# A change to a kernel

A Trainium2 kernel in raw Bass. Each change is traced through the code before it is run; then its result is given, and at the end why.

## The inputs

From the reference program:

~~~python
kernel_name = 'mk_audio_tower_d1_tok_aud1d768_r4_2fd6ad'
~~~

The reference program's inputs, by name, type and shape:

~~~text
x: float32 [64, 4000]
L0_tok_conv_w0: float32 [128, 1, 10]
L0_tok_ln_g0: float32 [128]
L0_tok_ln_b0: float32 [128]
L0_tok_conv_w1: float32 [128, 128, 3]
L0_tok_ln_g1: float32 [128]
L0_tok_ln_b1: float32 [128]
L0_tok_conv_w2: float32 [128, 128, 3]
L0_tok_ln_g2: float32 [128]
L0_tok_ln_b2: float32 [128]
L0_tok_conv_w3: float32 [128, 128, 3]
L0_tok_ln_g3: float32 [128]
L0_tok_ln_b3: float32 [128]
L0_tok_conv_w4: float32 [128, 128, 3]
L0_tok_ln_g4: float32 [128]
L0_tok_ln_b4: float32 [128]
L0_tok_conv_w5: float32 [128, 128, 2]
L0_tok_ln_g5: float32 [128]
L0_tok_ln_b5: float32 [128]
L0_tok_conv_w6: float32 [128, 128, 2]
L0_tok_ln_g6: float32 [128]
L0_tok_ln_b6: float32 [128]
L0_tok_fln_g: float32 [128]
L0_tok_fln_b: float32 [128]
L0_tok_proj_w: float32 [128, 192]
L0_tok_proj_b: float32 [192]
L0_attn_Wq: float32 [192, 192]
L0_attn_bq: float32 [192]
L0_attn_Wk: float32 [192, 192]
L0_attn_bk: float32 [192]
L0_attn_Wv: float32 [192, 192]
L0_attn_bv: float32 [192]
L0_attn_Wo: float32 [192, 192]
L0_attn_bo: float32 [192]
L0_ffn_router_w: float32 [192, 8]
L0_ffn_w_gate: float32 [8, 192, 192]
L0_ffn_w_up: float32 [8, 192, 192]
L0_ffn_w_down: float32 [8, 192, 192]
L0_ffn_ws_gate: float32 [192, 768]
L0_ffn_ws_up: float32 [192, 768]
L0_ffn_ws_down: float32 [768, 192]
L0_ffn_sg_w: float32 [192, 1]
L0_ffn_sg_b: float32 [1]
~~~

## The kernel

This version passes the check below. Parts that the changes do not touch are left out, as marked.

~~~python
from contextlib import ExitStack
from typing import NamedTuple
import concourse.bass as bass
import numpy as np
from concourse import mybir
F32 = mybir.dt.float32
BF16 = mybir.dt.bfloat16
ALU = mybir.AluOpType
ACT = mybir.ActivationFunctionType
AX = mybir.AxisListType
P = 128
CLIPS, SAMPLES, FRAMES = 64, 4000, 12
TAPS0, STRIDE0 = 10, 5
HALF_START = 1920
HALF_SAMPLES = 2005
CHUNK = 20
CHUNK_SAMPLES = STRIDE0 * (CHUNK - 1) + TAPS0
CHUNK_STEP = STRIDE0 * CHUNK
ITERS = 10
RING0, RING1, STEP2 = 40, 20, 10
BATCH_T = 8
TAPS = {1: 3, 2: 3, 3: 3, 4: 3, 5: 2, 6: 2}
TILES = {3: 49, 4: 24, 5: 12, 6: 6}
BLOCK0 = {1: 0, 2: 3, 3: 6, 4: 9, 5: 12, 6: 14}
BLOCKS, EARLY_BLOCKS = 16, 6
EPS = 1e-5
E, HEADS, HD = 192, 12, 16
TOK = CLIPS * FRAMES
TT, NT = 96, 8
FT, NF = 128, 6
HALF = TOK // 2
EXPERTS = 8
HC, ROUTED_HC = 18, 12
SLOTS = [(1, 0, 4, 0), (2, 4, 4, 1), (1, 4, 4, 0), (2, 8, 2, 1),
         (1, 8, 4, 0), (1, 12, 4, 0), (2, 0, 4, 0), (1, 16, 4, 0)]
NS = len(SLOTS)
C1_SLOT = [0, 2, 4, 5, 7]
C2_FIRST, C2_MID, C2_LAST = 6, 1, 3
BANKS = 4
BATCH = {0: 1, 2: 2, 3: 3, 5: 4, 6: 5}
FIRST_SLOTS = [s for s in range(NS) if SLOTS[s][3] == 0]
CH_STAGE, CH_GRAM, CH_QUAD, CH_SPLIT = {0: 2, 3: 3}, {1: 2, 4: 3}, {2: 2, 5: 3}, {4: 2, 7: 3}
CH_RSTD = {2: (2, 0), 3: (2, 1), 5: (3, 0), 6: (3, 1)}
SPLIT_STEPS = 5
CONSTS = 5
TOK_CONSTS = 3
ATT_LOADS = 14
QKV_GROUPS = 16
CHUNK_ORDER = list(range(ROUTED_HC, HC)) + list(range(ROUTED_HC))
DOWN_BLOCKS = ROUTED_HC // 3 * 4 + HC - ROUTED_HC
DOWN = [(list(range(ROUTED_HC, HC)), list(range(DOWN_BLOCKS - (HC - ROUTED_HC), DOWN_BLOCKS)), 2 * (HC - ROUTED_HC))]
for _e in range(EXPERTS):
    _c, _b = 3 * (_e // 2) + _e % 2, 4 * (_e // 2) + 2 * (_e % 2)
    DOWN.append(([_c, _c + 1], [_b, _b + 1], 2 * (HC - ROUTED_HC) + 2 * (_c + 2)))
def ffn_order():
    out, down = [], 0
    for v in range(2 * HC):
        out.append(("hidden", v))
        if down < len(DOWN) and DOWN[down][2] + 1 <= v:
            out.append(("down", down))
            down += 1
    return out + [("down", d) for d in range(down, len(DOWN))]
FFN_ORDER = ffn_order()
def number(i, s):
    if isinstance(i, int) and i == 0:
        return FIRST_SLOTS.index(s)
    return i * NS + (s - (NS - len(FIRST_SLOTS)))
# ... lines 68 to 80 left out
def group(i, s):
    first = isinstance(i, int) and i == 0
    if first and s not in FIRST_SLOTS:
        return None
    layer, t0, tiles, back = SLOTS[s]
    n = number(i, s)
    used = n - BANKS
    if first:
        used = n - BANKS if n >= BANKS else None
    at = n if first else s + len(FIRST_SLOTS)
    par, bank = at % 2, at % BANKS
    if layer == 1:
        q = t0 // 4
        inputs = [(2 * t - 2) % RING0 for t in range(t0, t0 + 4)]
        if q == 4:
            free = (number(i, C2_FIRST),)
        elif first:
            free = ()
        else:
            free = (number_before(i, C2_FIRST) if q == 0 else number(i, C2_MID if q < 3 else C2_LAST),)
        return Group(n, 1, inputs, RING0, t0, tiles, bank, par, (), used, free, 5 * i + q + 1)
    inputs = [(2 * m - 1) % RING1 for m in range(t0, t0 + tiles)]
    q = (2 * (t0 + tiles - 1) + 1) // 4
    fed = number(i, C1_SLOT[q]) if back == 0 else number_before(i, C1_SLOT[q])
    return Group(n, 2, inputs, RING1, (i - back) * STEP2 + t0, tiles, bank, par, (fed,), used, (), None)
def number_before(i, s):
    if isinstance(i, int):
        return number(i - 1, s)
    return i * NS + (s - (NS - len(FIRST_SLOTS)) - NS)
BEFORE_TAIL = len(FIRST_SLOTS) + NS * (ITERS - 1)
# ... lines 111 to 115 left out
    for it in range(ITERS):
# ... lines 117 to 150 left out
TAIL = tail()
GROUPS = BEFORE_TAIL + len(TAIL)
def back(i, s, d):
    if isinstance(i, int) and i == 0:
        at = FIRST_SLOTS.index(s) - d
        return group(0, FIRST_SLOTS[at]) if at >= 0 else None
    z = (s - d) % NS
    if z <= s:
        return group(i, z)
    if isinstance(i, int):
        return group(i - 1, z)
    g = group(i, z)
    less = lambda v: None if v is None else v - NS
    return g._replace(n=number_before(i, z), fed=tuple(map(less, g.fed)), bank_free=less(g.bank_free),
                      out_free=tuple(map(less, g.out_free)),
                      out=g.out - STEP2 if g.layer == 2 else g.out)
def audio_tower(nc: bass.Bass, x, conv_w, w0_rows, pick_term, shift, columns, ident, ident_b, proj, proj_b, wq, wk, wv, wo,
                router, gate, up, down, clip_rows, clip_mask, head_rows, rank, out):
    with ExitStack() as ctx:
        def sb(name, shape, dt=F32):
            return ctx.enter_context(nc.sbuf_tensor(name, shape, dt))
        def sem(name):
            return ctx.enter_context(nc.semaphore(name))
        shared = sb("shared", [P, DOWN_BLOCKS * E])
        wd_sb = shared[:, :].rearrange("p (b e) -> p b e", e=E)
        cw = shared[:, 0:BLOCKS * P].rearrange("p (k c) -> p k c", c=P)
        x_sb = shared[:, BLOCKS * P:BLOCKS * P + HALF_SAMPLES]
        cmean = sb("cmean", [P, BLOCKS])
        w0 = sb("w0", [P, P])
        w0mean = sb("w0mean", [P, 1])
        w0rest = sb("w0rest", [P, P])
        w0term = sb("w0term", [P, 3, P], BF16)
        w0_stack = sb("w0_stack", [P, P], BF16)
        pick_sb = sb("pick_sb", [P, 3])
        w0T = sb("w0T", [P, TAPS0])
        gram = sb("gram", [TAPS0, TAPS0])
        shift_sb = sb("shift_sb", [TAPS0, 2 * CHUNK_STEP])
        gband = sb("gband", [CHUNK_SAMPLES, CHUNK * TAPS0])
        col = sb("col", [P, 16])
        id_f = sb("id_f", [P, P])
        id_b = sb("id_b", [P, P], BF16)
        neg_half, eps = sb("neg_half", [P, CHUNK]), sb("eps", [P, 4])
        stage = sb("stage", [P, 2, CHUNK_SAMPLES])
        stageT = sb("stageT", [CHUNK_SAMPLES, P])
        quad = sb("quad", [P, CHUNK, TAPS0])
        var0 = sb("var0", [P, CHUNK])
        vare0 = sb("vare0", [P, CHUNK])
        rstd0 = sb("rstd0", [P, CHUNK])
        xs = sb("xs", [P, CHUNK, TAPS0])
# ... lines 200 to 214 left out
        proj_sb, proj_b_sb, ones = sb("proj_sb", [P, E]), sb("proj_b_sb", [1, E]), sb("ones", [1, TT])
# ... lines 216 to 239 left out
        small = sb("small", [P, 8, NF])
        silu = sq[:, :, 0:HALF]
        ps = ctx.enter_context(nc.psum_tensor("ps", [P, 8, 512], F32))
        prod = [ps[:, b, :] for b in range(BANKS)]
        turn = ps[:, 4, :]
        c0_ps = ps[:, 5:7, :]
        chunk_ps = ps[:, 7, 0:CHUNK * TAPS0]
        term_ps = ps[:, 7, :].bitcast(BF16)[:, 512:]
        setup_ps = ps[:, 7, :]
        x_in, w0_in, cw_in, cw2_in, col_in = (sem(n) for n in ("x_in", "w0_in", "cw_in", "cw2_in", "col_in"))
        consts = sem("consts")
        w0_step = sem("w0_step")
        w0_turned, gram_made, gband_made, gband_ready = (
            sem(n) for n in ("w0_turned", "gram_made", "gband_made", "gband_ready"))
        cmean_step, cw_ready = sem("cmean_step"), sem("cw_ready")
        staged, stage_turned, stage_copied, gram_x = (
            sem(n) for n in ("staged", "stage_turned", "stage_copied", "gram_x"))
        quad_made, var0_made, vare0_made, rstd0_made, split_step = (
            sem(n) for n in ("quad_made", "var0_made", "vare0_made", "rstd0_made", "split_step"))
        terms_turned, terms_copied, conv0_done, act0_done = (
            sem(n) for n in ("terms_turned", "terms_copied", "conv0_done", "act0_done"))
# ... lines 261 to 282 left out
        def window(c):
            s = stage[:, c, :]
            return bass.AP(tensor=s.tensor, offset=s.offset, ap=[list(s.ap[0]), [STRIDE0, CHUNK], [1, TAPS0]])
        def tiles(buf, first, n):
            return buf[:, bass.ds(first * P, n * P)] if not isinstance(first, int) else buf[:, first * P:(first + n) * P]
        def wait(eng, s, value):
            if not isinstance(value, int) or value > 0:
                eng.wait_ge(s, value)
        def qkv_copy(g, copy):
            b = (4 + g) % 8
            if g < 12:
                dst, t = (qT if g < 6 else kT), g % 2
                return copy(dst[:, (g % 6) // 2, HALF * t:HALF * t + HALF], ps[:, b, 0:HALF])
            return copy(vext[:, 2 * (g - 12):2 * (g - 12) + 2, :, 0:HD],
                        ps[0:TT, b, 0:2 * E].rearrange("p (a h d) -> p a h d", h=HEADS, d=HD))
        moved = nc.dram_tensor("moved", (TOK, E), F32).ap()
        W0_SPLIT = 10
        block = ctx.enter_context(nc.Block())
        @block.sync
        def _(sp):
            for h in range(2):
                sp.dma_start(x_sb[64 * h:64 * h + 64, :],
                             x[:, HALF_START * h:HALF_START * h + HALF_SAMPLES]).then_inc(x_in, 16)
            for t, src in ((w0, w0_rows), (pick_sb, pick_term), (shift_sb, shift), (id_f, ident), (id_b, ident_b)):
                sp.dma_start(t[:, :], src).then_inc(w0_in, 16)
            sp.dma_start(col[:, :], columns).then_inc(col_in, 16)
            sp.dma_start(cw[:, 0:EARLY_BLOCKS, :], conv_w[:, 0:EARLY_BLOCKS, :]).then_inc(cw_in, 16)
            sp.dma_start(cw[:, EARLY_BLOCKS:, :], conv_w[:, EARLY_BLOCKS:, :]).then_inc(cw2_in, 16)
            for t, src in ((proj_sb, proj), (proj_b_sb, proj_b)):
                sp.dma_start(t[:, :], src).then_inc(proj_in, 16)
            for pair, src in ((wq_sb, wq), (wk_sb, wk), (wv_sb, wv), (wo_sb, wo), (wr_sb, router)):
                sp.dma_start(pair[0][:, :], src[0:P, :]).then_inc(att_in, 16)
                sp.dma_start(pair[1][:, :], src[P:, :]).then_inc(att_in, 16)
            for t, src in ((clip_rows_sb, clip_rows), (clip_mask_sb, clip_mask), (head_rows_sb, head_rows), (rank_sb, rank)):
                sp.dma_start(t[:, :], src).then_inc(att_in, 16)
            for pair, src in ((wg_sb, gate), (wu_sb, up)):
                sp.dma_start(pair[0][:, :], src[0:P, :]).then_inc(ffn_in, 16)
                sp.dma_start(pair[1][:, :], src[P:, :]).then_inc(ffn_in, 16)
            sp.wait_ge(act_done, GROUPS)
            sp.dma_start(wd_sb, down).then_inc(down_in, 16)
            sp.wait_ge(h2_ready, NT // 2)
            sp.dma_start(moved.rearrange("(a p) e -> p a e", p=TT), h2).then_inc(h2_moved, 16)
            sp.wait_ge(h2_moved, 16)
            sp.dma_start(acc, moved.rearrange("(f p) e -> p f e", p=FT)).then_inc(h2_moved, 16)
            for k in range(NF // 2):
                sp.wait_ge(acc_done, NF * EXPERTS + 2 * (k + 1))
                sp.dma_start(out.rearrange("(f p) e -> p f e", p=FT)[:, 2 * k:2 * k + 2, :],
                             acc[:, 2 * k:2 * k + 2, :]).then_inc(stored, 16)
            sp.wait_ge(stored, 16 * (NF // 2))
        @block.tensor
        def _(pe):
            def chunk_turn(c, par):
                pe.wait_ge(staged, c + 1)
                wait(pe, quad_made, c)
                nc.tensor.transpose(chunk_ps[0:CHUNK_SAMPLES, 0:P], stage[:, par, :], id_f[:, :]).then_inc(stage_turned, 1)
            def chunk_gram(c):
                pe.wait_ge(stage_copied, c + 1)
                nc.tensor.matmul(chunk_ps[:, :], stageT[:, :], gband[:, :],
                                 start=True, stop=True).then_inc(gram_x, 1)
            def batch_turn(b, m, chunks, read):
                pe.wait_ge(split_step, SPLIT_STEPS * chunks)
                pe.wait_ge(quad_made, read)
                wait(pe, terms_copied, m)
                t0 = BATCH_T * (b % 5)
                for k in range(BATCH_T // 2):
                    last = nc.tensor.transpose(term_ps[:, P * k:P * k + P],
                                               terms[:, t0 + 2 * k:t0 + 2 * k + 2, :].rearrange("p t k -> p (t k)"), id_b[:, :])
                last.then_inc(terms_turned, 1)
            def batch_multiply(m):
                pe.wait_ge(terms_copied, m + 1)
                wait(pe, act0_done, m)
                nc.tensor.matmul(c0_ps[:, 0, :], w0_stack[0:64, :], termsT[0:64, :], start=True, stop=True)
                nc.tensor.matmul(c0_ps[:, 1, :], w0_stack[64:128, :], termsT[64:128, :],
                                 start=True, stop=True).then_inc(conv0_done, 1)
            def multiply(g, between=None):
                if g.batch is not None:
# ... lines 359 to 372 left out
            def turn_group(g):
                pe.wait_ge(norm_done, g.n + 1)
                wait(pe, act_done, g.n)
                for t in range(g.tiles):
                    last = nc.tensor.transpose(turn[:, P * t:P * t + P], yn[:, g.par, P * t:P * t + P], id_f[:, :])
                last.then_inc(turned, 1)
            def step(i, s, last):
                m = 5 * i + BATCH[s] if s in BATCH and not (last and BATCH[s] == 5) else None
                between = None
                if m is not None:
                    b = BATCH[s]
                    read = 2 if last else 2 + sum(z < s for z in CH_GRAM)
                    between = (b, m, 2 * i + (1 if b < 2 else 2 if b < 5 else 3), 2 * i + read)
                g = group(i, s)
                if g is None and m is not None:
                    batch_turn(*between)
                if g is not None:
                    multiply(g, between)
                    g2 = back(i, s, 2)
                    if g2 is not None:
                        turn_group(g2)
                if m is not None:
                    batch_multiply(m)
                if not last:
                    if s in CH_STAGE:
                        chunk_turn(2 * i + CH_STAGE[s], CH_STAGE[s] % 2)
                    if s in CH_GRAM:
                        chunk_gram(2 * i + CH_GRAM[s])
            pe.wait_ge(w0_in, 5 * 16)
            pe.wait_ge(w0_step, 3)
            nc.tensor.transpose(setup_ps[:, 0:TAPS0], w0[0:TAPS0, :], id_f[0:TAPS0, 0:TAPS0]).then_inc(w0_turned, 1)
            pe.wait_ge(gram_made, 1)
            nc.tensor.matmul(setup_ps[0:TAPS0, 32:32 + TAPS0], w0T[:, :], w0T[:, :], start=True, stop=True).then_inc(w0_turned, 1)
            pe.wait_ge(gram_made, 2)
            for t in range(CHUNK):
                at = CHUNK_STEP - STRIDE0 - STRIDE0 * t
                last = nc.tensor.matmul(setup_ps[0:CHUNK_SAMPLES, P + TAPS0 * t:P + TAPS0 * t + TAPS0],
                                        shift_sb[:, at:at + CHUNK_SAMPLES], gram[:, :], start=True, stop=True)
            last.then_inc(gband_made, 1)
            pe.wait_ge(gband_ready, 1)
            for c in range(2):
                chunk_turn(c, c)
                chunk_gram(c)
            pe.wait_ge(w0_step, W0_SPLIT)
            batch_turn(0, 0, 1, 2)
            batch_multiply(0)
            pe.wait_ge(consts, CONSTS)
            pe.wait_ge(cw_ready, 1)
            for s in range(NS):
                step(0, s, False)
            with pe.Fori(1, ITERS - 1) as i:
                for s in range(NS):
# ... lines 425 to 461 left out
            def turn_tokens(which):
                for t in range(2):
                    pe.wait_ge(ln_norm, NT * which + 4 * (t + 1))
                    for a in range(4 * t, 4 * t + 4):
                        at = TT * (a % 4)
                        nc.tensor.transpose(ps[:, t, at:at + TT], y[:, a, 0:P], id_f[0:TT, 0:TT])
                        last = nc.tensor.transpose(ps[0:E - P, 2 + t, at:at + TT], y[:, a, P:E], id_f[0:TT, 0:TT])
                    last.then_inc(ln_turned, 1)
# ... lines 470 to 494 left out
            for step_a in range(NT + 3):
# ... lines 496 to 513 left out
                if 0 <= a < NT:
                    pe.wait_ge(heads_done, a + 1)
                    nc.tensor.transpose(ps[:, 7, 256:256 + TT], heads_out[:, 0:P], id_f[0:TT, 0:TT])
                    nc.tensor.transpose(ps[0:E - P, 7, 256 + TT:256 + 2 * TT], heads_out[:, P:E],
                                        id_f[0:TT, 0:TT]).then_inc(heads_turned, 1)
                a = step_a - 2
                if 0 <= a < NT:
# ... lines 521 to 545 left out
            def hidden_units(v):
                c, t = CHUNK_ORDER[v // 2], v % 2
                wait(pe, hid_ready, v - 1)
                tok = slice(HALF * t, HALF * t + HALF)
                for k, w in enumerate((wg_sb, wu_sb)):
                    o = ps[:, 2 * (v % 2) + k, 0:HALF]
                    nc.tensor.matmul(o, w[0][:, P * c:P * c + P], yT_a[:, tok], start=True, stop=False)
                    last = nc.tensor.matmul(o, w[1][:, P * c:P * c + P], yT_b[:, tok], start=False, stop=True)
                last.then_inc(hid_done, 1)
# ... lines 555 to 572 left out
        def _(act):
            def square(g):
                act.wait_ge(conv_done, g.n + 1)
                wait(act, var_done, g.n - 1)
                nc.scalar.activation(sq[:, g.par, 0:g.tiles * P], prod[g.bank][:, 0:g.tiles * P], ACT.Square,
                                     scale=P ** -0.5).then_inc(sq_done, 1)
            def gelu(g):
                act.wait_ge(turned, g.n + 1)
                for n in g.out_free:
                    act.wait_ge(conv_done, n + 1)
                nc.scalar.activation(tiles(acts[g.layer], g.out, g.tiles), turn[:, 0:g.tiles * P], ACT.Gelu,
                                     bias=col[:, 8 + g.layer:9 + g.layer], scale=col[:, g.layer:g.layer + 1]).then_inc(act_done, 1)
            def gelu0(b, m, free):
                act.wait_ge(conv0_done, m + 1)
                if free is not None:
                    act.wait_ge(conv_done, free + 1)
                t0 = BATCH_T * (b % 5)
                ring = early[:, t0 * P:(t0 + BATCH_T) * P].rearrange("p (k two l) -> p two k l", two=2, l=P)
                nc.scalar.activation(ring, c0_ps[:, :, :].rearrange("p two (k l) -> p two k l", l=P), ACT.Gelu,
                                     bias=col[:, 8:9], scale=col[:, 0:1]).then_inc(act0_done, 1)
            def step(i, s, last):
                g = group(i, s)
                if g is not None and (g1 := back(i, s, 1)) is not None:
                    square(g1)
                z = s - 1
                if z in BATCH and not (last and BATCH[z] == 5):
                    b = BATCH[z]
                    if b == 5:
                        free = number(i, C1_SLOT[1])
                    elif b == 4:
                        free = number(i, C1_SLOT[0])
                    else:
                        free = None if isinstance(i, int) and i == 0 else number_before(i, C1_SLOT[b + 1])
                    gelu0(b, 5 * i + b, free)
                if g is not None and (g3 := back(i, s, 3)) is not None:
                    gelu(g3)
            act.wait_ge(col_in, 16)
            act.wait_ge(consts, CONSTS)
            gelu0(0, 0, None)
            for s in range(NS):
                step(0, s, False)
            with act.Fori(1, ITERS - 1) as i:
                for s in range(NS):
                    step(i, s, False)
            for s in range(NS):
                step(ITERS - 1, s, True)
            squared, acted = BEFORE_TAIL - 1, BEFORE_TAIL - 3
            every = [group(ITERS - 1, NS - 3 + k) for k in range(3)] + TAIL
# ... lines 621 to 632 left out
            for t, (a, b) in enumerate(((0, 4), (4, 6))):
                act.wait_ge(fln_back, t + 1)
                for j in range(a, b):
                    last = nc.scalar.activation(ordered[:, j, :, :],
# ... lines 637 to 639 left out
            for k in range(NT // 2):
                act.wait_ge(proj_done, k + 1)
                nc.scalar.activation(h1[:, 2 * k:2 * k + 2, :], ps[0:TT, 4 + k, 0:2 * E].rearrange("p (a e) -> p a e", e=E),
                                     ACT.Copy).then_inc(h1_ready, 1)
            def copy_tokens(which):
                for t in range(2):
                    act.wait_ge(ln_turned, 2 * which + t + 1)
                    nc.scalar.activation(yT_a[:, HALF * t:HALF * t + HALF], ps[:, t, 0:HALF], ACT.Copy).then_inc(yTa_ready, 1)
            copy_tokens(0)
            for g in range(0, QKV_GROUPS, 2):
                act.wait_ge(qkv_done, g + 1)
                qkv_copy(g, lambda o, i: nc.scalar.activation(o, i, ACT.Copy)).then_inc(qkv_by_act, 1)
            for step_a in range(NT + 3):
                a = step_a
                if a < NT:
                    act.wait_ge(shifted, a + 1)
                    nc.scalar.activation(att[:, a % 2, :, :], att[:, a % 2, :, :], ACT.Exp, scale=HD ** -0.5).then_inc(exp_done, 1)
                a = step_a - 3
                if 0 <= a < NT:
                    act.wait_ge(heads_turned, a + 1)
                    nc.scalar.activation(yT_a[:, TT * a:TT * a + TT], ps[:, 7, 256:256 + TT], ACT.Copy).then_inc(heads_copied, 1)
                    nc.scalar.activation(yT_b[0:E - P, TT * a:TT * a + TT], ps[0:E - P, 7, 256 + TT:256 + 2 * TT],
                                         ACT.Copy).then_inc(heads_copied, 1)
                a = step_a - 1
                if 0 <= a < NT:
                    act.wait_ge(att_turned, a + 1)
                    wait(act, values_done, a)
                    nc.scalar.activation(attT[:, :, :].rearrange("p (b h) k -> p b (h k)", b=3), ps[0:TT, 4:7, 0:4 * TT],
                                         ACT.Copy).then_inc(att_copied, 1)
            copy_tokens(1)
            act.wait_ge(router_step, 3)
            nc.scalar.activation(prob[:, :, :], prob[:, :, :], ACT.Exp).then_inc(router_exp, 1)
            nc.scalar.activation(small[:, 1, :], logits[:, :, EXPERTS], ACT.Exp, scale=-1.0).then_inc(router_exp, 1)
            for v in range(2 * HC):
                act.wait_ge(hid_done, v + 1)
                wait(act, hid_ready, v - 1)
                nc.scalar.activation(silu[:, v % 2, :], ps[:, 2 * (v % 2), 0:HALF], ACT.Silu).then_inc(silu_done, 1)
        @block.gpsimd
        def _(pool):
            def stage_chunk(c, par):
                wait(pool, split_step, SPLIT_STEPS * (c - 2) + 1)
                pool.tensor_copy(stage[:, par, :], x_sb[:, bass.ds(c * CHUNK_STEP, CHUNK_SAMPLES)]
                                 if not isinstance(c, int) else x_sb[:, c * CHUNK_STEP:c * CHUNK_STEP + CHUNK_SAMPLES]).then_inc(staged, 1)
            def rstd_chunk(c, half):
                pool.wait_ge(vare0_made, c + 1)
                wait(pool, split_step, SPLIT_STEPS * (c - 1) + 1)
                v = slice(CHUNK // 2 * half, CHUNK // 2 * (half + 1))
                pool.tensor_tensor(rstd0[:, v], vare0[:, v], neg_half[:, v], ALU.pow).then_inc(rstd0_made, 1)
            def rstd_group(g):
                pool.wait_ge(var_done, g.n + 1)
                t = g.tiles
                pool.tensor_tensor(vare[:, g.par, 0:t], var[:, g.par, 0:t], eps[:, 0:t], ALU.add).then_inc(rstd_step, 1)
                pool.wait_ge(rstd_step, g.n + 1)
                wait(pool, norm_done, g.n - 1)
                pool.tensor_tensor(rstd[:, g.par, 0:t], vare[:, g.par, 0:t], neg_half[:, 0:t], ALU.pow).then_inc(rstd_done, 1)
            def step(i, s, last):
                if group(i, s) is not None and (g1 := back(i, s, 1)) is not None:
                    rstd_group(g1)
                if not last:
                    if s in CH_STAGE:
                        stage_chunk(2 * i + CH_STAGE[s], CH_STAGE[s] % 2)
                    if s in CH_RSTD:
                        rstd_chunk(2 * i + CH_RSTD[s][0], CH_RSTD[s][1])
            pool.memset(neg_half[:, :], -0.5).then_inc(consts, 1)
            pool.memset(eps[:, :], EPS).then_inc(consts, 1)
            pool.memset(terms[:, :, :], 0.0).then_inc(consts, 1)
            pool.memset(early[:, (RING0 - 2) * P:RING0 * P], 0.0).then_inc(consts, 1)
            pool.memset(x1[:, (RING1 - 1) * P:RING1 * P], 0.0).then_inc(consts, 1)
            pool.wait_ge(x_in, 32)
            pool.wait_ge(consts, CONSTS)
            stage_chunk(0, 0)
            stage_chunk(1, 1)
            for c in range(2):
                for half in range(2):
                    rstd_chunk(c, half)
            for s in range(NS):
                step(0, s, False)
            with pool.Fori(1, ITERS - 1) as i:
                for s in range(NS):
                    step(i, s, False)
            for s in range(NS):
                step(ITERS - 1, s, True)
            for g in [group(ITERS - 1, NS - 1)] + TAIL:
                rstd_group(g)
            pool.wait_ge(act_done, GROUPS)
            pool.memset(ones[:, :], 1.0).then_inc(tok_consts, 1)
            pool.memset(yT_b[64:65, :], 1.0).then_inc(tok_consts, 1)
            pool.wait_ge(tok_consts, 2)
            pool.memset(vext, 1.0).then_inc(tok_consts, 1)
            def rstd_tokens(k, sem_in, at, rows, n):
                pool.wait_ge(sem_in, at)
                pool.tensor_scalar(vtok[0:rows, 0:n], mv[0:rows, 0:n, 1], 1.0, EPS, ALU.mult, ALU.add).then_inc(tok_var, 1)
                pool.wait_ge(tok_var, k + 1)
                pool.tensor_tensor(rtok[0:rows, 0:n], vtok[0:rows, 0:n], neg_half[0:rows, 0:n], ALU.pow).then_inc(tok_rstd, 1)
            rstd_tokens(0, fln_stats, 2, P, 6)
            rstd_tokens(1, ln_stats, 2, TT, NT)
            rstd_tokens(2, ln_stats, 4, TT, NT)
        @block.vector
        def _(dve):
            def copy_terms(m):
                dve.wait_ge(terms_turned, m + 1)
                wait(dve, conv0_done, m)
                nc.vector.tensor_copy(termsT[:, :], term_ps[:, 0:512]).then_inc(terms_copied, 1)
            def copy_stage(c):
                dve.wait_ge(stage_turned, c + 1)
                wait(dve, gram_x, c)
                nc.vector.tensor_copy(stageT[:, :], chunk_ps[0:CHUNK_SAMPLES, 0:P]).then_inc(stage_copied, 1)
            def quad_chunk(c, par):
                dve.wait_ge(gram_x, c + 1)
                wait(dve, vare0_made, c)
                nc.vector.tensor_tensor(quad[:, :, :], chunk_ps[:, :].rearrange("p (t k) -> p t k", k=TAPS0),
                                        window(par), ALU.mult).then_inc(quad_made, 1)
            def var_chunk(c):
                dve.wait_ge(quad_made, c + 1)
                nc.vector.tensor_reduce(var0[:, :], quad[:, :, :], AX.X, ALU.add).then_inc(var0_made, 1)
                dve.wait_ge(var0_made, c + 1)
                wait(dve, rstd0_made, 2 * c)
                nc.vector.tensor_scalar(vare0[:, :], var0[:, :], 0.0, EPS, ALU.max, ALU.add).then_inc(vare0_made, 1)
            def split_chunk(c, par, used):
                dve.wait_ge(rstd0_made, 2 * c + 2)
                k = SPLIT_STEPS * c
                wait(dve, split_step, k)
                nc.vector.tensor_tensor(xs[:, :, :], window(par), rstd0[:, :].unsqueeze(2).to_broadcast([P, CHUNK, TAPS0]),
                                        ALU.mult).then_inc(split_step, 1)
                dve.wait_ge(split_step, k + 1)
                if used is not None:
                    dve.wait_ge(terms_turned, used)
                t = terms[:, CHUNK * par:CHUNK * par + CHUNK, :]
                def section(a, n):
                    return t[:, :, TAPS0 * a:TAPS0 * (a + n)].rearrange("p t (s k) -> p t s k", k=TAPS0)
                def again(v, n):
                    return v[:, :, :].unsqueeze(2).to_broadcast([P, CHUNK, n, TAPS0])
                nc.vector.tensor_copy(section(0, 3), again(xs, 3)).then_inc(split_step, 1)
                dve.wait_ge(split_step, k + 2)
                nc.vector.tensor_tensor(xrest[:, :, :], xs[:, :, :], t[:, :, 0:TAPS0], ALU.subtract).then_inc(split_step, 1)
                dve.wait_ge(split_step, k + 3)
                nc.vector.tensor_copy(section(3, 2), again(xrest, 2)).then_inc(split_step, 1)
                dve.wait_ge(split_step, k + 4)
                nc.vector.tensor_tensor(t[:, :, 5 * TAPS0:6 * TAPS0], xrest[:, :, :], t[:, :, 3 * TAPS0:4 * TAPS0],
                                        ALU.subtract).then_inc(split_step, 1)
            def sum_group(g):
                dve.wait_ge(sq_done, g.n + 1)
                wait(dve, rstd_step, g.n - 1)
                nc.vector.tensor_reduce(var[:, g.par, 0:g.tiles], sq[:, g.par, 0:g.tiles * P].rearrange("p (t c) -> p t c", c=P),
                                        AX.X, ALU.add).then_inc(var_done, 1)
            def norm_group(g):
                dve.wait_ge(rstd_done, g.n + 1)
                wait(dve, turned, g.n - 1)
                t = g.tiles
                nc.vector.tensor_tensor(yn[:, g.par, 0:t * P].rearrange("p (t c) -> p t c", c=P),
                                        prod[g.bank][:, 0:t * P].rearrange("p (t c) -> p t c", c=P),
                                        rstd[:, g.par, 0:t].unsqueeze(2).to_broadcast([P, t, P]), ALU.mult).then_inc(norm_done, 1)
            def step(i, s, last):
                if not last and s in CH_GRAM:
                    copy_stage(2 * i + CH_GRAM[s])
                if not last and s in CH_QUAD:
                    quad_chunk(2 * i + CH_QUAD[s], CH_QUAD[s] % 2)
                g = group(i, s)
                if g is not None and (g2 := back(i, s, 2)) is not None:
                    norm_group(g2)
                if s in BATCH and not (last and BATCH[s] == 5):
                    copy_terms(5 * i + BATCH[s])
                if g is not None and (g1 := back(i, s, 1)) is not None:
                    sum_group(g1)
                if not last:
                    if s in CH_QUAD:
                        var_chunk(2 * i + CH_QUAD[s])
                    if s in CH_SPLIT:
                        c = CH_SPLIT[s]
                        split_chunk(2 * i + c, c % 2, 5 * i + (3 if c == 2 else 5))
            dve.wait_ge(w0_in, 5 * 16)
            done = [0]
            def w0_next(ins):
                done[0] += 1
                ins.then_inc(w0_step, 1)
                dve.wait_ge(w0_step, done[0])
            w0_next(nc.vector.tensor_reduce(w0mean[:, :], w0[:, :], AX.X, ALU.add))
            w0_next(nc.vector.tensor_scalar(w0mean[:, :], w0mean[:, :], -1.0 / P, None, ALU.mult))
            w0_next(nc.vector.tensor_scalar(w0[:, :], w0[:, :], w0mean[:, 0:1], None, ALU.add))
            dve.wait_ge(w0_turned, 1)
            nc.vector.tensor_copy(w0T[:, :], setup_ps[:, 0:TAPS0]).then_inc(gram_made, 1)
            dve.wait_ge(w0_turned, 2)
            nc.vector.tensor_scalar(gram[:, :], setup_ps[0:TAPS0, 32:32 + TAPS0], 1.0 / P, None, ALU.mult).then_inc(gram_made, 1)
            dve.wait_ge(gband_made, 1)
            nc.vector.tensor_copy(gband[:, :], setup_ps[0:CHUNK_SAMPLES, P:P + CHUNK * TAPS0]).then_inc(gband_ready, 1)
            w0_next(nc.vector.tensor_copy(w0term[:, 0, :], w0[:, :]))
            w0_next(nc.vector.tensor_tensor(w0rest[:, :], w0[:, :], w0term[:, 0, :], ALU.subtract))
            w0_next(nc.vector.tensor_copy(w0term[:, 1, :], w0rest[:, :]))
            w0_next(nc.vector.tensor_tensor(w0term[:, 2, :], w0rest[:, :], w0term[:, 1, :], ALU.subtract))
            w0_next(nc.vector.tensor_scalar(w0_stack[:, :], w0term[:, 0, :], pick_sb[:, 0:1], None, ALU.mult))
            for k in (1, 2):
                w0_next(nc.vector.scalar_tensor_tensor(w0_stack[:, :], w0term[:, k, :], pick_sb[:, k:k + 1], w0_stack[:, :],
                                                       ALU.mult, ALU.add))
            assert done[0] == W0_SPLIT
            for c in range(2):
                copy_stage(c)
                quad_chunk(c, c)
                var_chunk(c)
            dve.wait_ge(consts, CONSTS)
            split_chunk(0, 0, None)
            split_chunk(1, 1, None)
            copy_terms(0)
            def centre(a, b, base):
                nc.vector.tensor_reduce(cmean[:, a:b], cw[:, a:b, :], AX.X, ALU.add).then_inc(cmean_step, 1)
                dve.wait_ge(cmean_step, base + 1)
                nc.vector.tensor_scalar(cmean[:, a:b], cmean[:, a:b], -1.0 / P, None, ALU.mult).then_inc(cmean_step, 1)
                dve.wait_ge(cmean_step, base + 2)
                for k in range(a, b):
                    last = nc.vector.tensor_scalar(cw[:, k, :], cw[:, k, :], cmean[:, k:k + 1], None, ALU.add)
                last.then_inc(cw_ready, 1)
            dve.wait_ge(cw_in, 16)
            centre(0, EARLY_BLOCKS, 0)
            for s in range(NS):
                step(0, s, False)
            dve.wait_ge(cw2_in, 16)
            centre(EARLY_BLOCKS, BLOCKS, 2)
            with dve.Fori(1, ITERS - 1) as i:
                for s in range(NS):
                    step(i, s, False)
            for s in range(NS):
                step(ITERS - 1, s, True)
            every = [group(ITERS - 1, NS - 2), group(ITERS - 1, NS - 1)] + TAIL
            normed = 0
# ... lines 863 to 884 left out
            def norm_tokens(which, h, ready):
# ... lines 886 to 895 left out
                for a in range(NT):
                    nc.vector.tensor_scalar(y[:, a, :], h[:, a, :], mv[0:TT, a, 0:1], rtok[0:TT, a:a + 1],
                                            ALU.subtract, ALU.mult).then_inc(ln_norm, 1)
                for t in range(2):
                    dve.wait_ge(ln_turned, 2 * which + t + 1)
# ... lines 901 to 906 left out
            for step_a in range(NT + 2):
# ... lines 908 to 919 left out
                if 0 <= a < NT:
# ... lines 921 to 926 left out
                    nc.vector.tensor_tensor(heads_out[:, :].rearrange("p (c r d) -> p r c d", r=4, d=HD),
                                            o[:, :, 0:HD].rearrange("p (r c) d -> p r c d", c=3),
                                            rsum[:, :].rearrange("p (r c) -> p r c", c=3).unsqueeze(3).to_broadcast([TT, 4, 3, HD]),
                                            ALU.mult).then_inc(heads_done, 1)
            for k in range(NT // 2):
                dve.wait_ge(out_done, k + 1)
# ... lines 933 to 936 left out
            def router_next(ins):
                steps[0] += 1
                ins.then_inc(router_step, 1)
                dve.wait_ge(router_step, steps[0])
            def wide(v):
                return v.unsqueeze(2).to_broadcast([P, NF, EXPERTS])
# ... lines 943 to 966 left out
            def gate_units(v):
                c, t = CHUNK_ORDER[v // 2], v % 2
                dve.wait_ge(silu_done, v + 1)
                nc.vector.tensor_tensor(hidden[:, c, HALF * t:HALF * t + HALF], ps[:, 2 * (v % 2) + 1, 0:HALF], silu[:, v % 2, :],
                                        ALU.mult).then_inc(hid_ready, 1)
            def add_down(d):
                for f in range(NF):
                    if f % 2 == 0:
                        dve.wait_ge(down_done, NF // 2 * d + f // 2 + 1)
                    if d == 0:
                        dve.wait_ge(h2_moved, 32)
                        weight = small[:, 1, f:f + 1]
                    else:
                        dve.wait_ge(acc_done, NF * (d - 1) + f + 1)
                        weight = gates[:, f, d - 1:d]
                    nc.vector.scalar_tensor_tensor(acc[:, f, :], ps[:, 4 + f // 2, E * (f % 2):E * (f % 2) + E], weight, acc[:, f, :],
                                                   ALU.mult, ALU.add).then_inc(acc_done, 1)
            for kind, k in FFN_ORDER:
                (gate_units if kind == "hidden" else add_down)(k)
def layout(a):
    f, b16 = np.float32, mybir.dt.np(BF16)
    w0 = a["L0_tok_conv_w0"][:, 0, :].T
    rows, pick = np.zeros((P, P), f), np.zeros((P, 3), f)
    for side in (0, 64):
        for section, term in enumerate((0, 1, 2, 0, 1, 0)):
            at = side + TAPS0 * section
            rows[at:at + TAPS0] = w0
            pick[at:at + TAPS0, term] = 1
    shift = np.zeros((TAPS0, 2 * CHUNK_STEP), f)
    shift[:, CHUNK_STEP - STRIDE0:CHUNK_STEP - STRIDE0 + TAPS0] = np.eye(TAPS0, dtype=f)
    names = [f"ln_g{k}" for k in range(7)] + ["fln_g"] + [f"ln_b{k}" for k in range(7)] + ["fln_b"]
    def with_bias(w, bias):
        return np.concatenate([w, bias[None, :]])
    def by_head(w):
        out = np.zeros((w.shape[0], HEADS, 32), f)
        out[:, :, 0:HD] = w.reshape(w.shape[0], HEADS, HD)
        return out.reshape(w.shape[0], HEADS * 32)
    def beside(w, shared):
        w = np.concatenate([w.transpose(1, 0, 2).reshape(E, EXPERTS * E), shared], axis=1)
        return np.concatenate([w, np.zeros((1, w.shape[1]), f)])
    router = np.concatenate([a["L0_ffn_router_w"], a["L0_ffn_sg_w"]], axis=1)
# ... lines 1008 to 1015 left out
    down[:, 4 * (EXPERTS // 2):] = a["L0_ffn_ws_down"].reshape(HC - ROUTED_HC, P, E).transpose(1, 0, 2)
    clip = np.arange(HALF) // FRAMES % 8
    same = clip[None, :] == np.arange(8)[:, None]
    head_rows = np.zeros((8, P), b16)
    for r in range(4):
        head_rows[np.arange(8), 32 * r + HD + np.arange(8)] = 1
    return {
        "x": a["x"],
        "conv_w": np.concatenate([a[f"L0_tok_conv_w{k}"].transpose(1, 2, 0) for k in range(1, 7)], axis=1),
        "w0_rows": rows, "pick_term": pick, "shift": shift,
        "columns": np.stack([a[f"L0_tok_{n}"] for n in names], axis=1),
        "ident": np.eye(P, dtype=f), "ident_b": np.eye(P, dtype=b16),
        "proj": a["L0_tok_proj_w"], "proj_b": a["L0_tok_proj_b"][None, :],
        "wq": by_head(with_bias(a["L0_attn_Wq"].T, a["L0_attn_bq"])),
        "wk": by_head(with_bias(a["L0_attn_Wk"].T, a["L0_attn_bk"])),
        "wv": with_bias(a["L0_attn_Wv"].T, a["L0_attn_bv"]),
        "wo": with_bias(a["L0_attn_Wo"].T, a["L0_attn_bo"]),
        "router": with_bias(router, router_bias),
        "gate": beside(a["L0_ffn_w_gate"], a["L0_ffn_ws_gate"]),
        "up": beside(a["L0_ffn_w_up"], a["L0_ffn_ws_up"]),
# ... lines 1036 to 1038 left out
        "rank": np.tile(np.arange(EXPERTS, 0, -1, dtype=f), (P, NF)),
    }
def kernel(**inputs):
    import concourse.bacc as bacc
    from concourse.bass_utils import run_bass_kernel_spmd as run
    arrays = {k: np.ascontiguousarray(v) for k, v in layout({k: np.asarray(v) for k, v in inputs.items()}).items()}
    nc = bacc.Bacc("TRN2", target_bir_lowering=False, num_devices=1)
    ins = {k: nc.dram_tensor(f"in_{k}", v.shape, mybir.dt.from_np(v.dtype), kind="ExternalInput").ap()
           for k, v in arrays.items()}
    out = nc.dram_tensor("out", (TOK, E), F32, kind="ExternalOutput").ap()
    audio_tower(nc, **ins, out=out)
    r = run(nc, [{f"in_{k}": v for k, v in arrays.items()}], core_ids=[0])
    return r.results[0]["out"].reshape(CLIPS, FRAMES, E)
~~~

## The check

Each version is built for the chip and then run in the instruction-level simulator with its race detector on. The run must end, and the outputs must be finite and agree with the reference within bounds. A version can fail by a data race, a semaphore race, a deadlock, NaN or inf, wrong values, a read of memory that it has not written, or a refusal by the build. The simulator fills memory that was never written with NaN and refuses most reads of bytes that still belong to an earlier tile.

## Change 1, to the kernel above

~~~diff
--- before.py
+++ after.py
@@ -13,9 +13,11 @@
 TAPS0, STRIDE0 = 10, 5
 HALF_START = 1920
 HALF_SAMPLES = 2005
+FIRST_SAMPLES = 205
 CHUNK = 20
 CHUNK_SAMPLES = STRIDE0 * (CHUNK - 1) + TAPS0
 CHUNK_STEP = STRIDE0 * CHUNK
+SHIFT_AT = (CHUNK // 6) * 6 * STRIDE0
 ITERS = 10
 RING0, RING1, STEP2 = 40, 20, 10
 BATCH_T = 8
@@ -43,6 +45,8 @@
 CH_RSTD = {2: (2, 0), 3: (2, 1), 5: (3, 0), 6: (3, 1)}
 SPLIT_STEPS = 5
 CONSTS = 5
+SECTIONS = 6
+GROW = SECTIONS * TAPS0
 TOK_CONSTS = 3
 ATT_LOADS = 14
 QKV_GROUPS = 16
@@ -164,7 +168,7 @@
     return g._replace(n=number_before(i, z), fed=tuple(map(less, g.fed)), bank_free=less(g.bank_free),
                       out_free=tuple(map(less, g.out_free)),
                       out=g.out - STEP2 if g.layer == 2 else g.out)
-def audio_tower(nc: bass.Bass, x, conv_w, w0_rows, pick_term, shift, columns, ident, ident_b, proj, proj_b, wq, wk, wv, wo,
+def audio_tower(nc: bass.Bass, x, conv_w, w0_rows, pick_term, diagonal, shift, columns, ident, ident_b, proj, proj_b, wq, wk, wv, wo,
                 router, gate, up, down, clip_rows, clip_mask, head_rows, rank, out):
     with ExitStack() as ctx:
         def sb(name, shape, dt=F32):
@@ -182,9 +186,11 @@
         w0term = sb("w0term", [P, 3, P], BF16)
         w0_stack = sb("w0_stack", [P, P], BF16)
         pick_sb = sb("pick_sb", [P, 3])
-        w0T = sb("w0T", [P, TAPS0])
-        gram = sb("gram", [TAPS0, TAPS0])
-        shift_sb = sb("shift_sb", [TAPS0, 2 * CHUNK_STEP])
+        w0T = sb("w0T", [P, GROW])
+        diagonal_sb = sb("diagonal_sb", [GROW, GROW])
+        gram = sb("gram", [GROW, GROW])
+        shift_sb = sb("shift_sb", [GROW, SHIFT_AT + CHUNK_SAMPLES])
+        table_warm = sb("table_warm", [P, 1])
         gband = sb("gband", [CHUNK_SAMPLES, CHUNK * TAPS0])
         col = sb("col", [P, 16])
         id_f = sb("id_f", [P, P])
@@ -246,7 +252,7 @@
         chunk_ps = ps[:, 7, 0:CHUNK * TAPS0]
         term_ps = ps[:, 7, :].bitcast(BF16)[:, 512:]
         setup_ps = ps[:, 7, :]
-        x_in, w0_in, cw_in, cw2_in, col_in = (sem(n) for n in ("x_in", "w0_in", "cw_in", "cw2_in", "col_in"))
+        x_in, x_rest_in, w0_in, tables_in, cw_in, cw2_in, col_in = (sem(n) for n in ("x_in", "x_rest_in", "w0_in", "tables_in", "cw_in", "cw2_in", "col_in"))
         consts = sem("consts")
         w0_step = sem("w0_step")
         w0_turned, gram_made, gband_made, gband_ready = (
@@ -300,13 +306,17 @@
         block = ctx.enter_context(nc.Block())
         @block.sync
         def _(sp):
-            for h in range(2):
-                sp.dma_start(x_sb[64 * h:64 * h + 64, :],
-                             x[:, HALF_START * h:HALF_START * h + HALF_SAMPLES]).then_inc(x_in, 16)
-            for t, src in ((w0, w0_rows), (pick_sb, pick_term), (shift_sb, shift), (id_f, ident), (id_b, ident_b)):
+            def samples(lo, hi, arrived):
+                for h in range(2):
+                    sp.dma_start(x_sb[64 * h:64 * h + 64, lo:hi], x[:, HALF_START * h + lo:HALF_START * h + hi]).then_inc(arrived, 16)
+            for t, src in ((w0, w0_rows), (id_f, ident)):
                 sp.dma_start(t[:, :], src).then_inc(w0_in, 16)
+            samples(0, FIRST_SAMPLES, x_in)
+            for t, src in ((diagonal_sb, diagonal), (shift_sb, shift), (pick_sb, pick_term), (id_b, ident_b)):
+                sp.dma_start(t[:, :], src).then_inc(tables_in, 16)
+            sp.dma_start(cw[:, 0:EARLY_BLOCKS, :], conv_w[:, 0:EARLY_BLOCKS, :]).then_inc(cw_in, 16)
             sp.dma_start(col[:, :], columns).then_inc(col_in, 16)
-            sp.dma_start(cw[:, 0:EARLY_BLOCKS, :], conv_w[:, 0:EARLY_BLOCKS, :]).then_inc(cw_in, 16)
+            samples(FIRST_SAMPLES, HALF_SAMPLES, x_rest_in)
             sp.dma_start(cw[:, EARLY_BLOCKS:, :], conv_w[:, EARLY_BLOCKS:, :]).then_inc(cw2_in, 16)
             for t, src in ((proj_sb, proj), (proj_b_sb, proj_b)):
                 sp.dma_start(t[:, :], src).then_inc(proj_in, 16)
@@ -398,21 +408,22 @@
                         chunk_turn(2 * i + CH_STAGE[s], CH_STAGE[s] % 2)
                     if s in CH_GRAM:
                         chunk_gram(2 * i + CH_GRAM[s])
-            pe.wait_ge(w0_in, 5 * 16)
+            pe.wait_ge(w0_in, 2 * 16)
             pe.wait_ge(w0_step, 3)
-            nc.tensor.transpose(setup_ps[:, 0:TAPS0], w0[0:TAPS0, :], id_f[0:TAPS0, 0:TAPS0]).then_inc(w0_turned, 1)
+            nc.tensor.transpose(setup_ps[:, 0:GROW], w0[0:GROW, :], id_f[0:GROW, 0:GROW]).then_inc(w0_turned, 1)
             pe.wait_ge(gram_made, 1)
-            nc.tensor.matmul(setup_ps[0:TAPS0, 32:32 + TAPS0], w0T[:, :], w0T[:, :], start=True, stop=True).then_inc(w0_turned, 1)
+            nc.tensor.matmul(setup_ps[0:GROW, 64:64 + GROW], w0T[:, :], w0T[:, :], start=True, stop=True).then_inc(w0_turned, 1)
             pe.wait_ge(gram_made, 2)
-            for t in range(CHUNK):
-                at = CHUNK_STEP - STRIDE0 - STRIDE0 * t
-                last = nc.tensor.matmul(setup_ps[0:CHUNK_SAMPLES, P + TAPS0 * t:P + TAPS0 * t + TAPS0],
-                                        shift_sb[:, at:at + CHUNK_SAMPLES], gram[:, :], start=True, stop=True)
+            for t in range(0, CHUNK, SECTIONS):
+                at, n = SHIFT_AT - STRIDE0 * t, TAPS0 * min(SECTIONS, CHUNK - t)
+                last = nc.tensor.matmul(setup_ps[0:CHUNK_SAMPLES, P + TAPS0 * t:P + TAPS0 * t + n],
+                                        shift_sb[0:n, at:at + CHUNK_SAMPLES], gram[0:n, 0:n], start=True, stop=True)
             last.then_inc(gband_made, 1)
             pe.wait_ge(gband_ready, 1)
-            for c in range(2):
-                chunk_turn(c, c)
-                chunk_gram(c)
+            chunk_turn(0, 0)
+            chunk_gram(0)
+            chunk_turn(1, 1)
+            chunk_gram(1)
             pe.wait_ge(w0_step, W0_SPLIT)
             batch_turn(0, 0, 1, 2)
             batch_multiply(0)
@@ -606,8 +617,9 @@
                     gelu0(b, 5 * i + b, free)
                 if g is not None and (g3 := back(i, s, 3)) is not None:
                     gelu(g3)
+            act.wait_ge(consts, CONSTS)
+            nc.scalar.activation(table_warm[:, :], neg_half[:, 0:1], ACT.Gelu)
             act.wait_ge(col_in, 16)
-            act.wait_ge(consts, CONSTS)
             gelu0(0, 0, None)
             for s in range(NS):
                 step(0, s, False)
@@ -693,13 +705,12 @@
                 wait(pool, norm_done, g.n - 1)
                 pool.tensor_tensor(rstd[:, g.par, 0:t], vare[:, g.par, 0:t], neg_half[:, 0:t], ALU.pow).then_inc(rstd_done, 1)
             def step(i, s, last):
+                if not last and s in CH_STAGE:
+                    stage_chunk(2 * i + CH_STAGE[s], CH_STAGE[s] % 2)
                 if group(i, s) is not None and (g1 := back(i, s, 1)) is not None:
                     rstd_group(g1)
-                if not last:
-                    if s in CH_STAGE:
-                        stage_chunk(2 * i + CH_STAGE[s], CH_STAGE[s] % 2)
-                    if s in CH_RSTD:
-                        rstd_chunk(2 * i + CH_RSTD[s][0], CH_RSTD[s][1])
+                if not last and s in CH_RSTD:
+                    rstd_chunk(2 * i + CH_RSTD[s][0], CH_RSTD[s][1])
             pool.memset(neg_half[:, :], -0.5).then_inc(consts, 1)
             pool.memset(eps[:, :], EPS).then_inc(consts, 1)
             pool.memset(terms[:, :, :], 0.0).then_inc(consts, 1)
@@ -712,6 +723,7 @@
             for c in range(2):
                 for half in range(2):
                     rstd_chunk(c, half)
+            pool.wait_ge(x_rest_in, 32)
             for s in range(NS):
                 step(0, s, False)
             with pool.Fori(1, ITERS - 1) as i:
@@ -807,7 +819,7 @@
                     if s in CH_SPLIT:
                         c = CH_SPLIT[s]
                         split_chunk(2 * i + c, c % 2, 5 * i + (3 if c == 2 else 5))
-            dve.wait_ge(w0_in, 5 * 16)
+            dve.wait_ge(w0_in, 2 * 16)
             done = [0]
             def w0_next(ins):
                 done[0] += 1
@@ -817,28 +829,30 @@
             w0_next(nc.vector.tensor_scalar(w0mean[:, :], w0mean[:, :], -1.0 / P, None, ALU.mult))
             w0_next(nc.vector.tensor_scalar(w0[:, :], w0[:, :], w0mean[:, 0:1], None, ALU.add))
             dve.wait_ge(w0_turned, 1)
-            nc.vector.tensor_copy(w0T[:, :], setup_ps[:, 0:TAPS0]).then_inc(gram_made, 1)
+            nc.vector.tensor_copy(w0T[:, :], setup_ps[:, 0:GROW]).then_inc(gram_made, 1)
+            dve.wait_ge(tables_in, 4 * 16)
             dve.wait_ge(w0_turned, 2)
-            nc.vector.tensor_scalar(gram[:, :], setup_ps[0:TAPS0, 32:32 + TAPS0], 1.0 / P, None, ALU.mult).then_inc(gram_made, 1)
-            dve.wait_ge(gband_made, 1)
-            nc.vector.tensor_copy(gband[:, :], setup_ps[0:CHUNK_SAMPLES, P:P + CHUNK * TAPS0]).then_inc(gband_ready, 1)
+            nc.vector.scalar_tensor_tensor(gram[:, :], setup_ps[0:GROW, 64:64 + GROW], 1.0 / P, diagonal_sb[:, :],
+                                           ALU.mult, ALU.mult).then_inc(gram_made, 1)
             w0_next(nc.vector.tensor_copy(w0term[:, 0, :], w0[:, :]))
             w0_next(nc.vector.tensor_tensor(w0rest[:, :], w0[:, :], w0term[:, 0, :], ALU.subtract))
             w0_next(nc.vector.tensor_copy(w0term[:, 1, :], w0rest[:, :]))
+            dve.wait_ge(gband_made, 1)
+            nc.vector.tensor_copy(gband[:, :], setup_ps[0:CHUNK_SAMPLES, P:P + CHUNK * TAPS0]).then_inc(gband_ready, 1)
             w0_next(nc.vector.tensor_tensor(w0term[:, 2, :], w0rest[:, :], w0term[:, 1, :], ALU.subtract))
+            copy_stage(0)
             w0_next(nc.vector.tensor_scalar(w0_stack[:, :], w0term[:, 0, :], pick_sb[:, 0:1], None, ALU.mult))
+            quad_chunk(0, 0)
+            var_chunk(0)
+            copy_stage(1)
             for k in (1, 2):
                 w0_next(nc.vector.scalar_tensor_tensor(w0_stack[:, :], w0term[:, k, :], pick_sb[:, k:k + 1], w0_stack[:, :],
                                                        ALU.mult, ALU.add))
             assert done[0] == W0_SPLIT
-            for c in range(2):
-                copy_stage(c)
-                quad_chunk(c, c)
-                var_chunk(c)
+            quad_chunk(1, 1)
             dve.wait_ge(consts, CONSTS)
             split_chunk(0, 0, None)
-            split_chunk(1, 1, None)
-            copy_terms(0)
+            var_chunk(1)
             def centre(a, b, base):
                 nc.vector.tensor_reduce(cmean[:, a:b], cw[:, a:b, :], AX.X, ALU.add).then_inc(cmean_step, 1)
                 dve.wait_ge(cmean_step, base + 1)
@@ -847,8 +861,10 @@
                 for k in range(a, b):
                     last = nc.vector.tensor_scalar(cw[:, k, :], cw[:, k, :], cmean[:, k:k + 1], None, ALU.add)
                 last.then_inc(cw_ready, 1)
+            copy_terms(0)
             dve.wait_ge(cw_in, 16)
             centre(0, EARLY_BLOCKS, 0)
+            split_chunk(1, 1, None)
             for s in range(NS):
                 step(0, s, False)
             dve.wait_ge(cw2_in, 16)
@@ -992,8 +1008,10 @@
             at = side + TAPS0 * section
             rows[at:at + TAPS0] = w0
             pick[at:at + TAPS0, term] = 1
-    shift = np.zeros((TAPS0, 2 * CHUNK_STEP), f)
-    shift[:, CHUNK_STEP - STRIDE0:CHUNK_STEP - STRIDE0 + TAPS0] = np.eye(TAPS0, dtype=f)
+    shift = np.zeros((GROW, SHIFT_AT + CHUNK_SAMPLES), f)
+    for t in range(SECTIONS):
+        for j in range(TAPS0):
+            shift[TAPS0 * t + j, SHIFT_AT + STRIDE0 * t + j] = 1
     names = [f"ln_g{k}" for k in range(7)] + ["fln_g"] + [f"ln_b{k}" for k in range(7)] + ["fln_b"]
     def with_bias(w, bias):
         return np.concatenate([w, bias[None, :]])
@@ -1023,6 +1041,7 @@
         "x": a["x"],
         "conv_w": np.concatenate([a[f"L0_tok_conv_w{k}"].transpose(1, 2, 0) for k in range(1, 7)], axis=1),
         "w0_rows": rows, "pick_term": pick, "shift": shift,
+        "diagonal": np.kron(np.eye(SECTIONS, dtype=f), np.ones((TAPS0, TAPS0), f)),
         "columns": np.stack([a[f"L0_tok_{n}"] for n in names], axis=1),
         "ident": np.eye(P, dtype=f), "ident_b": np.eye(P, dtype=b16),
         "proj": a["L0_tok_proj_w"], "proj_b": a["L0_tok_proj_b"][None, :],
~~~

### Trace

1. The diff, in order.
   - Constants: `FIRST_SAMPLES` 205, `SHIFT_AT` (20//6)*6*5 = 90, `SECTIONS` 6, `GROW` 60.
   - SBUF: `w0T` becomes [128,60], `diagonal_sb` [60,60] is new, `gram` is [60,60], `shift_sb` is [60,195], and `table_warm` [128,1] is new.
   - Semaphores `x_rest_in` and `tables_in` are new; `w0_in` now counts two loads.
   - Sync: loads are reordered and x is split at column 205.
   - PE: setup transpose, Gram and gband matmuls are reshaped in bank 7; the chunk loop is unrolled.
   - ACT: a Gelu into `table_warm` is added and the `consts` wait moves up.
   - Pool: `stage_chunk` goes before `rstd_group`; an `x_rest_in` wait is added.
   - DVE: the prologue is interleaved, `split_chunk(1)` follows `centre`, and the Gram scaling becomes a masked multiply.
   - `layout`: `shift` is rebuilt and `diagonal` added.

2. Does the split x load cover every staged sample? `CHUNK_SAMPLES` = 105 and the step is 100. Chunk 0 reads columns 0:105 and chunk 1 reads 100:205, so 205 is exact. Pool waits `x_in` at 32, the full total of two DMAs, then stages both. Chunk 2 begins at 200 and chunk 19 ends at 2005; all are staged inside `step`, after `pool.wait_ge(x_rest_in, 32)`. Covered.

3. Loaded tables, reader by reader.
   - `w0` and `id_f`: PE and DVE both wait `w0_in` at 32, the whole total.
   - `diagonal_sb` and `pick_sb`: DVE reads them after `dve.wait_ge(tables_in, 4 * 16)`, again the total.
   - `shift_sb`: PE reads it after `gram_made` 2, which DVE posts after that wait.
   - `id_b`: `batch_turn(0, ...)` follows `w0_step` 10, also later than that wait.
   - `col`: ACT still waits `col_in` before `gelu0`.

   Partial DMA counts cannot satisfy any of these waits, which the Trainium skill's DMA page would otherwise warn about.

4. Gram arithmetic. `rows` holds six copies of the ten taps in rows 0 to 59, so `w0[0:GROW, :]` is [60,128]. The transpose gives [128,60] at bank 7 columns 0:60. The matmul gives [60,60] at columns 64:124, which does not overlap. `diagonal` is kron(I6, ones 10x10), so the scaled product becomes block diagonal, each block the old 10x10 Gram. The `scalar_tensor_tensor` has one PSUM input and one SBUF input, both starting at partition 0; the PSUM page allows one tensor input from PSUM.

5. Is the band the same? `shift[10u+j, 90+5u+j] = 1`. For t = 0, 6, 12, 18, `at` = 90, 60, 30, 0 and n = 60, 60, 60, 20. A one appears at output row s when at+s = 90+5u+j, giving s = 5t+5u+j: the place of tap j in frame t+u. The last frame has t=18, u=1, j=9, s=104, inside 105 rows. The largest slice end is 90+105 = 195, the table width. Output columns run 128:188, 188:248, 248:308, 308:328: all 200 columns are written. The old form, 95-5t with ones at 95+j, gave s = 5t+j, identical. Each matmul starts its own group and none accumulates later, so clearing the bank's bits loses nothing.

6. Bank 7 between PE and DVE in setup. Transpose, then DVE copy (`gram_made` 1), then Gram matmul, then DVE mask (`gram_made` 2), then band matmuls (`gband_made`), then DVE copy (`gband_ready`), then `chunk_turn(0,0)`. Every handover has a wait on the reading or writing instruction's completion. The three `w0term` operations placed between touch SBUF only.

7. Chunk prologue, can the two engines lock?
   - PE turns chunk 0 with `staged` 1; DVE `copy_stage(0)` raises `stage_copied` 1; PE multiplies (`gram_x` 1).
   - DVE `quad_chunk(0,0)` raises `quad_made` 1, which `chunk_turn(1,1)` waits for.
   - `var_chunk(0)` raises `vare0_made` 1; its `rstd0_made` bound is 0, so no wait.
   - `copy_stage(1)` waits `stage_turned` 2 and `gram_x` 1, both reachable. PE's `chunk_gram(1)` then needs `stage_copied` 2.
   - DVE finishes `w0_step` 10; the count is 3+3+1+1+2, matching the assert.
   - `quad_chunk(1,1)` waits `gram_x` 2 and `vare0_made` 1.

   No instruction waits on a later one.

8. `split_chunk(0)` before `var_chunk(1)`. The split waits `rstd0_made` 2; Pool's `rstd_chunk(0, ...)` needs only `vare0_made` 1. Then `var_chunk(1)` reduces into `var0`; the earlier reader of `var0` is finished because `quad_chunk(1)` waited `vare0_made` 1. Its write of `vare0` waits `rstd0_made` 2, so Pool has read the old values. Could Pool's `rstd_chunk(1, ...)` overwrite `rstd0` early? It waits `split_step` 1, posted by the multiply that reads it. The hazard is closed in both directions.

9. `split_chunk(1, 1, None)` after `centre`. PE's `batch_turn(0, 0, 1, 2)` needs `split_step` 5 and `quad_made` 2, both reached before `copy_terms(0)`. `copy_terms(0)` then meets `terms_turned` 1. The late split writes `terms` 20:40 while batches 0 and 1 read 0:8 and 8:16. Batch 2 reads 16:24 and asks for `split_step` 10. PE's `cw_ready` 1 wait is fed by `centre`, which comes behind `copy_terms(0)` and the `cw_in` wait. ACT's `gelu0(0)` waits `conv0_done` 1, posted by `batch_multiply(0)` before that. In `step(0,2)`, `quad_chunk(2)` asks for `vare0_made` 2, already posted.

10. Pool reorder: can `stage_chunk` ahead of `rstd_group` hang?
    - i=0, s=0: chunk 2 needs `split_step` 1, from the prologue.
    - i=0, s=3: chunk 3 needs 6, the first operation of `split_chunk(1)`, run before DVE's steps; it needs `rstd0_made` 4, which Pool posted before its own steps.
    - Middle, i=5, s=0: chunk 12 needs 51, chunk 10's split at i=4, s=4. At s=3 chunk 13 needs 56, chunk 11's split at i=4, s=7. That split needs `rstd_chunk(11, ...)` at Pool i=4, s=5 and 6, and group work whose Pool share is in steps already issued.
    - Last: i=9 stages nothing.

    The dependence always points to an earlier Pool step. Overwriting `stage` is safe, since the split's first operation follows the turn, Gram and quad of that chunk.

11. Added ACT instruction: it reads `neg_half[:, 0:1]` after `consts` 5, which covers the memset, and `neg_half` has no later printed writer. `table_warm` has no reader and no other writer, so its missing increment leaves nothing unordered. Default bias with a non-Copy function already occurs in the Exp calls.

12. Space and reuse. Net SBUF growth is a few hundred bytes per partition; the total cannot be formed from the printed lines. `wd_sb` overlays `x_sb` and `cw`, and its load waits `act_done` at `GROUPS`; every x load was waited for by Pool, and every staged chunk feeds those groups. Parts of `tail`, `multiply` and `layout` are left out, but the printed hunks do not alter them.

13. Nothing found survives. The riskiest new access is PE's read of `shift_sb` without its own DMA wait; DVE's `tables_in` wait ahead of the `gram_made` 2 increment closes it. Next is the delayed `split_chunk(1)`, closed by the prologue order and `split_step` 6 and 10. The forecast is that the version passes.

Verdict before the run: it passes the check (chance of passing: 91 in 100).

### Result

The version passed the check.

## Why change 1 passed

A near version failed with a semaphore race:

~~~text
SemaphoreRace: DVE (I-3082) waits for semaphore $101 w0_in >= 32, which can be met by SP (I-52) (incremented it to 16), SP (I-53) (incremented it to 32) and also by SP (I-56) (incremented it to 48), SP (I-57) (incremented it to 64): on hardware the wait may pass after either.
~~~

From that version to this one:

~~~diff
--- before.py
+++ after.py
@@ -253,5 +253,5 @@
         term_ps = ps[:, 7, :].bitcast(BF16)[:, 512:]
         setup_ps = ps[:, 7, :]
-        x_in, w0_in, cw_in, cw2_in, col_in = (sem(n) for n in ("x_in", "w0_in", "cw_in", "cw2_in", "col_in"))
+        x_in, x_rest_in, w0_in, tables_in, cw_in, cw2_in, col_in = (sem(n) for n in ("x_in", "x_rest_in", "w0_in", "tables_in", "cw_in", "cw2_in", "col_in"))
         consts = sem("consts")
         w0_step = sem("w0_step")
@@ -307,15 +307,15 @@
         @block.sync
         def _(sp):
-            def samples(lo, hi):
+            def samples(lo, hi, arrived):
                 for h in range(2):
-                    sp.dma_start(x_sb[64 * h:64 * h + 64, lo:hi], x[:, HALF_START * h + lo:HALF_START * h + hi]).then_inc(x_in, 16)
+                    sp.dma_start(x_sb[64 * h:64 * h + 64, lo:hi], x[:, HALF_START * h + lo:HALF_START * h + hi]).then_inc(arrived, 16)
             for t, src in ((w0, w0_rows), (id_f, ident)):
                 sp.dma_start(t[:, :], src).then_inc(w0_in, 16)
-            samples(0, FIRST_SAMPLES)
+            samples(0, FIRST_SAMPLES, x_in)
             for t, src in ((diagonal_sb, diagonal), (shift_sb, shift), (pick_sb, pick_term), (id_b, ident_b)):
-                sp.dma_start(t[:, :], src).then_inc(w0_in, 16)
+                sp.dma_start(t[:, :], src).then_inc(tables_in, 16)
             sp.dma_start(cw[:, 0:EARLY_BLOCKS, :], conv_w[:, 0:EARLY_BLOCKS, :]).then_inc(cw_in, 16)
             sp.dma_start(col[:, :], columns).then_inc(col_in, 16)
-            samples(FIRST_SAMPLES, HALF_SAMPLES)
+            samples(FIRST_SAMPLES, HALF_SAMPLES, x_rest_in)
             sp.dma_start(cw[:, EARLY_BLOCKS:, :], conv_w[:, EARLY_BLOCKS:, :]).then_inc(cw2_in, 16)
             for t, src in ((proj_sb, proj), (proj_b_sb, proj_b)):
@@ -724,5 +724,5 @@
                 for half in range(2):
                     rstd_chunk(c, half)
-            pool.wait_ge(x_in, 64)
+            pool.wait_ge(x_rest_in, 32)
             for s in range(NS):
                 step(0, s, False)
@@ -831,5 +831,5 @@
             dve.wait_ge(w0_turned, 1)
             nc.vector.tensor_copy(w0T[:, :], setup_ps[:, 0:GROW]).then_inc(gram_made, 1)
-            dve.wait_ge(w0_in, 6 * 16)
+            dve.wait_ge(tables_in, 4 * 16)
             dve.wait_ge(w0_turned, 2)
             nc.vector.scalar_tensor_tensor(gram[:, :], setup_ps[0:GROW, 64:64 + GROW], 1.0 / P, diagonal_sb[:, :],
~~~

The easiest place to break was the early start. `dve.wait_ge(w0_in, 2 * 16)` lets DVE reduce `w0` before the other tables arrive. That is sound only if every other increment of `w0_in` is ordered after that wait or after the two loads it counts, and here only the `w0` and `id_f` loads increment it. The four later loads use `tables_in`, waited at `4 * 16`.

In the near version those four loads also incremented `w0_in`, to a total of 96. The message shows SP (I-56) and SP (I-57), likely the `diagonal_sb` and `shift_sb` loads, as other increments able to meet DVE's wait for 32. The Trainium skill's DMA page gives the chip's side: up to 16 engines finish independently, completion is not FIFO per issuer, and two in-flight DMAs sharing a semaphore can pass a wait before the first has landed. So `w0` could have been read stale; that was not run on a chip.

The samples had the same form: `x_in` waited at 32 for the first columns, then at 64, with all four loads on it. The message does not name that pair. `x_rest_in` removes it, leaving `x_in` a total of 32 and `x_rest_in` 32.

The rule comes from the message and that page: a wait that leaves uncounted a DMA on its semaphore, ordered neither after the wait nor after the DMAs it counts, does not name which of them finished. (`sp.wait_ge(h2_moved, 16)` is sound although `h2_moved` later reaches 32, because the second load is issued only after that wait.)

The trace in hindsight. The forecast was right. Steps 2 and 3 decided it: they checked that 32 on `x_in`, 32 on `w0_in` and 64 on `tables_in` are each a full total, which is exactly what the near version lacked. Step 13 ranked `shift_sb` as the riskiest access rather than the early `w0_in` wait, though step 3 had closed both. Recounted sums include the band windows (90, 60, 30, 0; width 195), `w0_step` 10, and chunks 12 and 13 needing 51 and 56. The pass settles, for the simulator, the possible hang from the Pool reorder and the delayed `split_chunk(1, 1, None)`. Step 12 left the space total unformed; the build accepted it.

To carry over. When a change lets an engine start after only some of a group of DMA loads, check that the early loads have a semaphore of their own, or that every other load on it is ordered after the wait or after the early loads.
